# A change to a kernel

A Trainium2 kernel in raw Bass. Each change is traced through the code before it is run; then its result is given, and at the end why.

## The inputs

From the reference program:

~~~python
kernel_name = 'mk_gnn_resnorm_d4_gnn_r64_5759e9'
~~~

The reference program's inputs, by name, type and shape:

~~~text
x: float32 [100000, 32]
src: int32 [25000]
dst: int32 [25000]
edge_attr3_2x32: float32 [25000, 2, 32]
edge_attr_3: float32 [25000, 3]
edge_attr_32: float32 [25000, 32]
edge_weight: float32 [25000]
L0_gnn_w1: float32 [1, 64]
L0_gnn_b1: float32 [64]
L0_gnn_w2: float32 [64, 384]
L0_gnn_b2: float32 [384]
L2_gnn_W1: float32 [96, 64]
L2_gnn_b1: float32 [64]
L2_gnn_W2: float32 [64, 32]
L2_gnn_b2: float32 [32]
L3_gnn_W1: float32 [32, 32]
L3_gnn_b1: float32 [32]
L3_gnn_W2s: float32 [32, 64]
L3_gnn_b2s: float32 [64]
L3_gnn_W2d: float32 [32, 64]
L3_gnn_b2d: float32 [64]
L3_gnn_attn: float32 [1, 2, 32]
~~~

## The kernel

This version passes the check below. Parts that the changes do not touch are left out, as marked.

~~~python
from contextlib import ExitStack
from functools import partial
from math import pi, sqrt
import concourse.bass as bass
from concourse import mybir
N_NODES, FEAT = 100000, 32
N_EDGES = 25000
P = 128
T = -(-N_EDGES // P)
E_PAD = P * T
FULL = N_EDGES // T
EVEN = FULL // 16 * 16
PIECES = [(0, EVEN), (EVEN, FULL)]
REST = N_EDGES - FULL * T
LOG_LO = 7
HI = -(-(N_NODES >> LOG_LO) // 16) * 16
PAD_DST, PAD_NEXT = 131071, 131070
SKIP = 1 << 20
# ... lines 19 to 32 left out
SLOTS = 2
# ... lines 34 to 36 left out
GATHER_CHUNK = 28
CHUNKS = T // GATHER_CHUNK
SHORT_AFTER = 5
HIST_UNITS = GATHER_CHUNK // 2
HIST_SLOTS = HIST_UNITS // 2
# ... lines 42 to 50 left out
D_CHUNKS = N_NODES // (P * D_ROWS)
D_TAIL = N_NODES - D_CHUNKS * P * D_ROWS
TAIL_P, TAIL_ROWS = D_TAIL // 4, 4
NODE_STEPS = 3
# ... lines 55 to 63 stand in the diff
SLACK_HOTS = 30
def gnn_kernel(nc, x, src, dst, r_feat, rel, edge_attr, edge_weight, w1, b1, w2, b2,
               m_w1, m_b1, m_w2, m_b2, g_w1, g_b1, g_w2s, g_b2s, g_w2d, g_b2d, attn, out):
    f32, i32, f16 = mybir.dt.float32, mybir.dt.int32, mybir.dt.float16
    ALU, ACT, AX = mybir.AluOpType, mybir.ActivationFunctionType, mybir.AxisListType.X
    with ExitStack() as ctx:
# ... lines 70 to 75 left out
        pos_table = dram("pos_table", (HI * P, 1))
# ... lines 77 to 113 left out
        dst_i = sb("dst_i", [P, T], i32)
        nxt_i = sb("nxt_i", [P, T], i32)
# ... lines 116 to 118 left out
        dst_f = sb("dst_f", [P, T])
# ... lines 120 to 130 left out
        small = sb("small", [P, 4, T])
        small2 = sb("small2", [P, 4, T])
        idx_short = nxt_i
        idx_next = sb("idx_next", [P, T], i32)
        out_short = sb("out_short", [P, T], i32)
# ... lines 136 to 140 left out
        row_base = sb("row_base", [P, 1])
# ... lines 142 to 144 left out
        ones = sb("ones", [P, 32])
        eps_t, two_eps, three_eps = (sb(name, [P, 1]) for name in ("eps_t", "two_eps", "three_eps"))
        rows = sb("rows", [32, 8, P])
        diag = sb("diag", [P, P])
# ... lines 149 to 153 left out
        end_col = sb("end_col", [P, 32])
# ... lines 155 to 167 left out
        nodes_w = sb("nodes_w", [P, 2 * P])
        nodes_t = sb("nodes_t", [P, P])
        zero_hot = sb("zero_hot", [P, P], f16)
        banks = [ctx.enter_context(nc.psum_tensor(f"bank_{b}", [P, 512], f32)) for b in range(8)]
        loaded_dst, loaded_src, loaded_edges = sem("loaded_dst"), sem("loaded_src"), sem("loaded_edges")
        loaded_w, pads_ready = sem("loaded_w"), sem("pads_ready")
        pool_seq, consts_ready, dve_seq = sem("pool_seq"), sem("consts_ready"), sem("dve_seq")
        src_rows = [sem(f"src_rows_{c}") for c in range(CHUNKS)]
        dst_rows = [sem(f"dst_rows_{c}") for c in range(CHUNKS)]
        pos_rows = sem("pos_rows")
# ... lines 178 to 181 left out
        ends_ready, ends_turned = sem("ends_ready"), sem("ends_turned")
        carry_ready, carry_turned = sem("carry_ready"), sem("carry_turned")
        onehots_ready, onehots_used = sem("onehots_ready"), sem("onehots_used")
        digits_ready, lo_seq, lo_ready = sem("digits_ready"), sem("lo_seq"), sem("lo_ready")
        count_copied, pos_f_ready = sem("count_copied"), sem("pos_f_ready")
        counted, summed = sem("counted"), sem("summed")
        pos_turned, pos_int, pos_stored = sem("pos_turned"), sem("pos_int"), sem("pos_stored")
        weights_folded, cw_done = sem("weights_folded"), sem("cw_done")
        pre_ready, pre_turned = sem("pre_ready"), sem("pre_turned")
        hid_ready, radial_ready, radial_used = sem("hid_ready"), sem("radial_ready"), sem("radial_used")
# ... lines 192 to 212 left out
        quad_rows = [[sem(f"quad_rows_{k}_{s}") for s in range(SLOTS)] for k in (3, 4)]
# ... lines 214 to 218 left out
        msg_mm, msg_out = sem("msg_mm"), sem("msg_out")
        f_centered, f_squared, f_var, f_std = sem("f_centered"), sem("f_squared"), sem("f_var"), sem("f_std")
        prod_used, node_seq, a_weighed = sem("prod_used"), sem("node_seq"), sem("a_weighed")
        a_leaky = sem("a_leaky")
# ... lines 223 to 228 stand in the diff
        cv = carver(work_flat)
        iota16 = cv(P, HI, dt=f16)
        pre = cv(P, SLOTS, 2, HID0 + 1)
        hidT = cv(HID0 + 1, SLOTS, 2 * P)
# ... lines 233 to 238 left out
        cv = carver(A_sum[:].rearrange("p t f -> p (t f)"))
        x_out = cv(P, XP_SLOTS, D_ROWS, FEAT + 1)
        cv = carver(work_flat)
# ... lines 242 to 245 left out
        n_xT = small2[:].rearrange("p a t -> p (a t)")[:, 0:SLOTS * 3 * P].rearrange("p (s w) -> p s w", s=SLOTS)
        cv = carver(A_sum[:].rearrange("p t f -> p (t f)"))
        keys, top, top_i = cv(P, 3, T), cv(P, 3, TOP), cv(P, 3, TOP, dt=i32)
        kept, run, before, run_end, spare = cv(P, T), cv(P, T), cv(P, T), cv(P, T), cv(P, TOP)
        flag = cv(P, TOP)
        short_row_i = dst_f[:].bitcast(i32)
        cv = carver(A_sum[:, 2 * FEW:T, :].rearrange("p t f -> p (t f)"))
        keys2, top2, top2_i = cv(P, 3, FEW), cv(P, 3, FEW2), cv(P, 3, FEW2, dt=i32)
        idx_f, kept2, run2, flag2, row2 = (cv(P, FEW) for _ in range(5))
        bits2, flags2, idx2_new, end2, more2 = cv(P, FEW2, dt=i32), cv(P, FEW2), cv(P, FEW2, dt=i32), cv(P, FEW2), cv(P, FEW2)
        cv = carver(tmp_flat)
# ... lines 257 to 259 left out
        node_words = cv(P, 2 * HI)
        node_count, pos_f = node_words[:, 0:HI], node_words[:, HI:2 * HI]
        pos_t = node_words[:, 0:7 * P].rearrange("p (k l) -> p k l", l=P)
        pos_run, pos_spare = cv(P, HI), cv(P, HI)
        upto, all_ones = cv(P, P), cv(P, P)
        hi_digit, lo_digit, minus_lo = cv(P, T), cv(P, T), cv(P, T)
        cv = carver(work_flat)
# ... lines 267 to 269 left out
        cv = carver(tmp_flat)
# ... lines 271 to 273 left out
        leaky = cv(P, SLOTS, 4, HF)
        first_rows, msgT = cv(P, ENDS, HF), cv(P, GATHER_CHUNK * FEAT)
        cv = carver(r3[:])
        quad_max, alpha = cv(P, SLOTS, 4, HEADS), cv(P, GATHER_CHUNK + ENDS, HEADS)
# ... lines 278 to 288 stand in the diff
        pair_c, pair_d = pair(small2[:, 0:2, :]), pair(small2[:, 2:4, :])
        def flat(ap):
            return ap.rearrange("p a b -> p (a b)")
        def bcast(ap, n):
# ... lines 293 to 297 left out
        def pipeline(eng, *steps, after={}, loop=False):
            lag = len(steps) - 1
            def turn(i, parity):
                for k, step in enumerate(steps):
                    if step is None or isinstance(i, int) and not 0 <= i - k < QUADS:
                        continue
                    step(i - k, (parity - k) % SLOTS)
            i = 0
            while i < QUADS + lag:
                end = min([t for t in after if t >= i] + [QUADS - 1]) + 1
                pairs = (end - i) // 2
                if loop and i > lag and i % 2 == 0 and pairs > 1:
                    with eng.Fori(i // 2, i // 2 + pairs) as pair:
                        turn(pair * 2, 0)
                        turn(pair * 2 + 1, 1)
                    i += 2 * pairs
                else:
                    turn(i, i % 2)
# ... lines 316 to 326 left out
        HOOKS = dict(soft_max=12, exp_scores=13, weights=13, exp_rows=14, normalise=15, turn=16, take_turned=17, product=18,
# ... lines 328 to 338 left out
        def in_turn(*steps):
            for i in range(CHUNKS + len(steps) - 1):
                for k, step in enumerate(steps):
                    if 0 <= i - k < CHUNKS:
                        step(i - k)
        def staggered(*steps):
            for i in range(max(lag + times for _, lag, times in steps)):
# ... lines 346 to 372 left out
        def _(sp):
            sp.wait_ge(pads_ready, 1)
# ... lines 375 to 385 left out
            for a, b in PIECES:
                sp.dma_start(rel_t[a:b], rel[a * T:b * T, :].rearrange(main3, t=T)).then_inc(loaded_edges, 16)
# ... lines 388 to 395 left out
            sp.wait_ge(pads_ready, 2)
# ... lines 397 to 409 left out
            ):
                sp.dma_start(to, of).then_inc(loaded_w, 16)
# ... lines 412 to 425 left out
            sp.wait_ge(pos_int, 1)
            table = pos_table.rearrange("(h l) a -> h (l a)", l=P)
            whole = HI // P
            sp.dma_start(table[0:whole * P, :].rearrange("(k p) l -> p k l", p=P),
                         pos_t[:, 0:whole, :]).then_inc(pos_stored, 16)
            sp.dma_start(table[whole * P:HI, :], pos_t[0:HI - whole * P, whole, :]).then_inc(pos_stored, 16)
# ... lines 432 to 441 left out
            def exchange(k, of, order=range(CHUNKS)):
                for i, c in enumerate(order):
# ... lines 444 to 453 left out
            ahead = [1] + [last + 1 for _, last, _ in NODE_PAIRS[:2]] + [D_CHUNKS // 2]
# ... lines 455 to 484 left out
            def load_rf(q, slot, rest_row):
                sp.wait_ge(a_used, q + 1)
                for a, b in PIECES:
                    sp.dma_start(rf[a:b, slot], edges[a * T:b * T, :].rearrange("(p t) f -> p t f", t=T)
                                 [:, bass.ds(q * 4, 4), :]).then_inc(rf_in[slot], 16)
                sp.dma_start(rf[FULL:P, slot], edges[bass.ds(rest_row, 4), :].rearrange("(p t) f -> p t f", p=1)
# ... lines 491 to 502 left out
            sp.wait_ge(scattered, 16 * T)
        @block.gpsimd
        def _(pool):
            pool.memset(src_i[:], SKIP)
# ... lines 507 to 513 stand in the diff
            pool.memset(gw1[:], 0.0)
            pool.memset(src_wide[:, REST:T, FEAT], float(SKIP))
            pool.memset(A_src[:, REST:T, :], 0.0).then_inc(pads_ready, 1)
            pool.memset(ones[:], 1.0)
            pool.memset(eps_t[:], EPS)
# ... lines 519 to 530 left out
            pool.iota(edge_no, pattern=[[1, T]], base=1, channel_multiplier=T)
            pool.iota(iota16, pattern=[[1, HI]], base=0, channel_multiplier=0,
                      allow_small_or_imprecise_dtypes=True).then_inc(consts_ready, 1)
            node_limit, edge_limit = pool.to_reg(N_NODES - 1), pool.to_reg(E_PAD - 1)
            def gather(column, of, idx, limit, done, columns=range(T), keep=None):
                for t in columns:
                    if keep:
                        keep()
                    pool.indirect_dma_start(
                        out=column(t), out_offset=None, in_=of,
                        in_offset=bass.IndirectOffsetOnAxis(ap=idx[:, t:t + 1], axis=0),
                        bounds_check=limit, oob_is_err=False).then_inc(done(t), 16)
            pool.wait_ge(loaded_src, 48)
            pool.wait_ge(pads_ready, 2)
            issued = {"hist": 0, "radial": 0}
            def keep_to_histogram():
# ... lines 547 to 549 left out
                if k % 4 == 0 and need > 0:
                    pool.wait_ge(onehots_used, min(need, T // 2) + HIST_SLOTS)
            def keep_to_radial():
                issued["radial"] += 1
                k = issued["radial"]
                need = min(int(0.37 * k) - SLACK_PAIRS, PAIRS_CAP)
                if k % 4 == 0 and need > 0:
                    pool.wait_ge(prod_used, need + SLOTS)
# ... lines 558 to 564 stand in the diff
            pool.wait_ge(loaded_dst, 96)
            pool.wait_ge(zeros_stored, 80)
            gather_dst(range(DST_FIRST * GATHER_CHUNK), keep_to_histogram)
            pool.wait_ge(pos_stored, 32)
            gather(lambda t: pos_x[:, t:t + 1], pos_table, src_i, node_limit, lambda t: pos_rows, range(plain),
# ... lines 570 to 572 left out
            gather(lambda t: src_wide[:, t, :], x_pos, src_i, node_limit, lambda t: src_rows[t // GATHER_CHUNK],
                   range(plain, T), keep=keep_to_radial)
            gather_dst(range(DST_FIRST * GATHER_CHUNK, T), keep_to_radial)
# ... lines 576 to 608 left out
            def take_short(column, of, idx):
                return lambda t: pool.indirect_dma_start(
                    out=column(t), out_offset=None, in_=of,
                    in_offset=bass.IndirectOffsetOnAxis(ap=idx[:, t:t + 1], axis=0),
                    bounds_check=edge_limit, oob_is_err=False)
            def put_short(of, idx, column):
                return lambda t: pool.indirect_dma_start(
                    out=of, out_offset=bass.IndirectOffsetOnAxis(ap=idx[:, t:t + 1], axis=0),
# ... lines 617 to 621 left out
            first_out = put_short(edge_sums, out_short, lambda t: A_sum[:, t, :])
# ... lines 623 to 652 left out
            for i, c in enumerate(LAST_ORDER):
                pool.wait_ge(final_ready, i + 1)
                for t in range(c * GATHER_CHUNK, (c + 1) * GATHER_CHUNK):
                    pool.indirect_dma_start(
                        out=out, out_offset=bass.IndirectOffsetOnAxis(ap=out_i[:, t:t + 1], axis=0),
# ... lines 658 to 660 left out
        def _(act):
            done = {"root": 0, "square": 0, "norm": 0}
            def next_root(scale, bias=None):
                done["root"] += 1
                act.wait_ge(var_ready, done["root"])
                nc.scalar.activation(std[:], stat[:], ACT.Sqrt, scale=scale,
                                     bias=bias[:] if bias else 0.0).then_inc(std_ready, 1)
# ... lines 668 to 678 left out
            def norm(of):
                in_turn(*norm_steps(of))
            def next_square(of):
                done["square"] += 1
# ... lines 683 to 690 stand in the diff
                    slot = k % HIST_SLOTS
                    act.wait_ge(onehots_used, i * HIST_UNITS + (k + 1))
                    t = bass.ds(i * GATHER_CHUNK + (2 * k + 1), 1)
                    far = lo_far[:, slot, :]
                    nc.scalar.activation(far, iota16[:, 0:P], ACT.Abs, bias=minus_lo[:, t]).then_inc(lo_seq, 1)
# ... lines 696 to 703 stand in the diff
                act.wait_ge(x_loaded[c % X_SLOTS], 16 * (c // X_SLOTS + 1))
                if c == 0:
                    act.wait_ge(counted, 1)
                    act.wait_ge(node_pos_in, 32)
                if c >= XP_SLOTS:
                    act.wait_ge(x_stored[c % XP_SLOTS], 16 * (c // XP_SLOTS))
# ... lines 710 to 715 stand in the diff
                act.wait_ge(radial_ready, u + 1)
                nc.scalar.activation(hidT[:, slot, :], banks[slot][0:HID0 + 1, 0:2 * P], ACT.Relu,
                                     bias=b1col[:]).then_inc(hid_ready, 1)
                if copies and u % PAIRS_PER_COPY == 1:
                    copy_x(copies.pop(0))
            norm(A_dst)
            next_root(1.0)
# ... lines 723 to 742 left out
            def node_norms(c):
# ... lines 744 to 749 left out
                def node_square(half):
                    rows = slice(half * (n_rows // 2), (half + 1) * (n_rows // 2))
# ... lines 752 to 760 left out
            def nodes(first, last_pair, tail):
# ... lines 762 to 765 left out
                for i in range(len(units) + 1):
# ... lines 767 to 770 left out
                    if norms:
                        norms.pop(0)()
# ... lines 773 to 777 left out
            next_root(1.0)
# ... lines 779 to 788 left out
            def bring_src(q, slot):
                act.wait_ge(quad_rows[0][slot], q * 32 + (64 - 32 * slot))
                act.wait_ge(e_turned, q + 1)
                nc.scalar.copy(cat[:, slot, :, 0:32], A_src[:, bass.ds(q * 4, 4), :]).then_inc(e_cat, 1)
# ... lines 793 to 831 left out
            def exp_all():
                act.wait_ge(exp_req, 1)
                nc.scalar.activation(small2[:, 0:2, :], small2[:, 0:2, :], ACT.Exp).then_inc(exp_done, 1)
# ... lines 835 to 859 left out
            def columns_of(c):
                return slice(c * GATHER_CHUNK, (c + 1) * GATHER_CHUNK)
            first, early = slice(0, ENDS), range(EARLY)
# ... lines 863 to 903 left out
        def _(pe):
            def turn(out_ap, in_ap, n):
                return nc.tensor.transpose(out_ap, in_ap, ident[0:n, 0:n])
            seams = {"n": 0}
            def seam(width):
                seams["n"] += 1
                pe.wait_ge(ends_ready, 3 + seams["n"])
                turn(banks[6][0:width, 0:P], end_col[:, 0:width], P).then_inc(ends_turned, 1)
# ... lines 912 to 927 stand in the diff
                nc.tensor.matmul(banks[6 + h][:, 0:half], zero_hot[:], iota16[:, 0:half], start=True, stop=False)
            pe.sem_inc(onehots_used, HIST_SLOTS)
            for i in range(T // GATHER_CHUNK):
                for k in range(HIST_UNITS):
                    slot = k % HIST_SLOTS
                    pe.wait_ge(onehots_ready, i * HIST_UNITS + (k + 1))
                    pe.wait_ge(lo_ready, i * HIST_UNITS + (k + 1))
                    for j in range(2):
                        for h in range(2):
                            last = nc.tensor.matmul(banks[6 + h][:, 0:half], lo_hot[:, 2 * slot + j, :],
                                                    hi_hot[:, 2 * slot + j, h * half:(h + 1) * half],
                                                    start=False, stop=False)
                    last.then_inc(onehots_used, 1)
            for h in range(2):
                last = nc.tensor.matmul(banks[6 + h][:, 0:half], zero_hot[:], iota16[:, 0:half], start=False, stop=True)
            last.then_inc(counted, 1)
            pe.wait_ge(count_copied, 1)
            for h in range(2):
                of = node_count[:, h * half:(h + 1) * half]
                nc.tensor.matmul(banks[2 + h][:, 0:half], upto, of, start=True, stop=True)
                last = nc.tensor.matmul(banks[4 + h][:, 0:half], all_ones, of, start=True, stop=True)
            last.then_inc(summed, 1)
            pe.wait_ge(pos_f_ready, 1)
            for k in range(7):
# ... lines 952 to 957 stand in the diff
            def turn_pre(u, slot):
                pe.wait_ge(pre_ready, u + 1)
                pe.wait_ge(hid_ready, u + 1)
                for j in range(2):
                    last = turn(banks[slot][0:HID0 + 1, j * P:(j + 1) * P], pre[:, slot, j, :], P)
# ... lines 963 to 965 left out
            def radial_pair(i):
                for slot in range(SLOTS):
                    u = i * 2 + slot
                    pe.wait_ge(hid_ready, u + (1 + SLOTS))
# ... lines 970 to 979 left out
            turn(banks[6][0:1, P:2 * P], most_edges[:], P)
            turn(banks[6][0:1, 0:P], spare[:, 0:1], P).then_inc(count_turned, 1)
            for i in range(SHORT_AFTER * GATHER_CHUNK // 4, QUADS):
                radial_pair(i)
            seam(32)
            pe.sem_inc(n_mm, SLOTS)
            pe.sem_inc(n_turned, SLOTS * D_UNITS)
            def nodes(c, half, slot, parts, n_rows):
                pe.wait_ge(n_loaded[slot], half * 16 + 16)
                units = node_units(slot, n_rows)
                def turn_rows(j, s, nr):
                    pe.wait_ge(n_xt, c * D_UNITS + (j + 1))
                    for k in range(nr // 4):
                        r = j * UNIT_ROWS + 4 * k
                        last = turn(banks[s][:, k * parts:(k + 1) * parts],
# ... lines 995 to 997 left out
                for j, s, nr in units:
# ... lines 999 to 1003 left out
                    for k in range(nr // 4):
                        for w in range(2):
                            last = nc.tensor.matmul(banks[2 + 2 * w + s][0:parts, k * P:(k + 1) * P],
                                                    n_xT[:, s, k * parts:(k + 1) * parts],
                                                    nodes_w[:, w * P:(w + 1) * P], start=True, stop=True)
                    last.then_inc(n_mm, 1)
            for first, last_pair, tail in NODE_PAIRS:
                node_chunks(pe, nodes, first, last_pair, tail)
                if not tail:
                    seam(32)
                if first == 0:
                    pe.wait_ge(count_ready, 2)
                    turn(banks[6][0:1, 0:P], end_col[:, 0:1], P).then_inc(count_turned, 1)
            seam(32)
# ... lines 1018 to 1097 left out
        def _(v):
            ends_reg = []
            count = {"norm": 0, "seq": 0, "root": 0, "square": 0, "ends": 0, "turned": 0, "carry": 0}
            def step(ins):
                count["seq"] += 1
                ins.then_inc(dve_seq, 1)
                v.wait_ge(dve_seq, count["seq"])
            def done(ins, s, n):
                ins.then_inc(s, 1)
                v.wait_ge(s, n)
            def tt(o, a, b, op):
                return v.tensor_tensor(out=o, in0=a, in1=b, op=op)
            def ts(o, a, s1, op0, s2=None, op1=None):
                if op1 is None:
                    return v.tensor_scalar(o, a, s1, None, op0)
                return v.tensor_scalar(o, a, s1, s2, op0, op1)
            def stt(o, a, s, b, op0, op1):
                return v.scalar_tensor_tensor(out=o, in0=a, scalar=s, in1=b, op0=op0, op1=op1)
# ... lines 1116 to 1146 left out
            def seam(to, width, state_row, carry_row, mask, op0, op1, first, back=False, columns=None):
                e = 0 if back else to.shape[1] - 1
                count["ends"] += 1
                done(v.tensor_copy(end_col[:, 0:width], to[:, e, :]), ends_ready, count["ends"])
                v.wait_ge(ends_turned, count["ends"])
                w = slice(0, width)
                flip = slice(None, None, -1) if back else slice(None)
                step(v.tensor_tensor_scan(out=seam_state[w, flip], data0=rows[w, state_row, flip],
                                          data1=banks[6][w, 0:P][:, flip], initial=first, op0=op0, op1=op1))
                edge = P - 1 if back else 0
                step(v.memset(seam_shift[w, edge:edge + 1], first))
                count["carry"] += 1
                if back:
                    ins = tt(seam_shift[w, 0:P - 1], seam_state[w, 1:P], rows[w, carry_row, 0:P - 1], op0)
                else:
                    ins = tt(seam_shift[w, 1:P], seam_state[w, 0:P - 1], rows[w, carry_row, 1:P], op0)
                done(ins, carry_ready, count["carry"])
                v.wait_ge(carry_turned, count["carry"])
                step(v.tensor_copy(carry[:, w], banks[7][:, w]))
                def add_carry(at):
                    for f in range(width):
                        last = stt(to[:, at, f], mask[:, at], carry[:, f:f + 1], to[:, at, f], op0, op1)
                    step(last)
                def add_carry_few(at):
                    by_mask = carried[:, :, w]
                    step(tt(by_mask, bcast(mask[:, at], width), mid(carry[:, w], ENDS), op0))
                    step(tt(to[:, at, :], to[:, at, :], by_mask, op1))
                if columns:
                    return (add_carry_few if columns.stop - columns.start == ENDS else add_carry)(columns)
                columns = to.shape[1]
                before_it = dict(count)
                with v.If(ends_reg[0] > ENDS):
                    add_carry(slice(0, columns))
                    v.sem_inc(dve_seq, 1)
                count.update(before_it)
                with v.Else():
                    add_carry_few(slice(columns - ENDS, columns) if back else slice(0, ENDS))
            def scan(to, of, mask, op0, op1, first, back=False):
                flip = slice(None, None, -1) if back else slice(None)
                for f in range(of.shape[2]):
                    last = v.tensor_tensor_scan(out=to[:, flip, f], data0=mask[:, 0:of.shape[1]][:, flip], data1=of[:, flip, f],
                                                initial=first, op0=op0, op1=op1)
                return last
            def sums(to, of):
                step(scan(to, of, same, ALU.mult, ALU.add, 0.0))
                seam(to, of.shape[2], 0, 1, in_first, ALU.mult, ALU.add, 0.0)
            def maxima(to, of):
                step(scan(to, of, same_pen, ALU.add, ALU.max, -BIG))
                seam(to, of.shape[2], 2, 3, in_first_pen, ALU.add, ALU.max, -BIG)
            def spread(to, of, tmp):
                step(tt(tmp[:], of[:], bcast(is_last[:], of.shape[2]), ALU.mult))
                step(scan(to, tmp, not_last, ALU.mult, ALU.add, 0.0, back=True))
                seam(to, of.shape[2], 4, 5, in_final, ALU.mult, ALU.add, 0.0, back=True)
            v.memset(A_dst[:], 0.0).then_inc(gather_ok, 1)
            v.wait_ge(pads_ready, 2)
            v.wait_ge(consts_ready, 1)
            v.wait_ge(loaded_dst, 96)
# ... lines 1204 to 1209 stand in the diff
            step(ts(same_pen[:], same[:], -1.0, ALU.add, BIG, ALU.mult))
            step(ts(in_first[:], dst_f[:], dst_f[:, 0:1], ALU.is_equal))
            step(ts(in_first_pen[:], in_first[:], -1.0, ALU.add, BIG, ALU.mult))
            step(ts(stat[:], dst_f[:], float(N_NODES), ALU.is_lt))
            step(ts(in_final[:], dst_f[:], dst_f[:, T - 1:T], ALU.is_equal))
            step(tt(in_final[:], in_final[:], stat[:], ALU.mult))
            step(ts(stat[:], dst_f[:], float(-SKIP), ALU.add))
            step(tt(stat[:], stat[:], is_last[:], ALU.mult))
            step(ts(out_i[:], stat[:], float(SKIP), ALU.add))
            for k, e in enumerate((T - 1, 0)):
                count["ends"] += 1
                done(ts(diag[:], ident[:], dst_f[:, e:e + 1], ALU.mult), ends_ready, count["ends"])
                v.wait_ge(ends_turned, count["ends"])
# ... lines 1223 to 1225 left out
            step(tt(rows[:, 0, 1:P], last_row[:, 0:P - 1], last_row[:, 1:P], ALU.is_equal))
            step(tt(rows[:, 1, 1:P], last_row[:, 0:P - 1], first_row[:, 1:P], ALU.is_equal))
            step(ts(rows[:, 2:4, :], rows[:, 0:2, :], -1.0, ALU.add, BIG, ALU.mult))
            step(tt(rows[:, 5, 0:P - 1], last_row[:, 0:P - 1], first_row[:, 1:P], ALU.is_equal))
            step(tt(rows[:, 4, :], last_row, first_row, ALU.is_equal))
            step(tt(rows[:, 4, :], rows[:, 4, :], rows[:, 5, :], ALU.mult))
            total(end_col[:, 2:3], in_first[:])
            step(total(end_col[:, 3:4], in_final[:]))
            count["ends"] += 1
            done(tt(end_col[:, 0:1], end_col[:, 2:3], end_col[:, 3:4], ALU.max), ends_ready, count["ends"])
            v.wait_ge(ends_turned, count["ends"])
            step(total(end_col[0:1, 1:2], banks[6][0:1, 0:P], ALU.max))
            step(v.tensor_copy(n_ends[:], end_col[0:1, 1:2]))
# ... lines 1239 to 1245 left out
            step(ts(std[:], dst_f[:], float(N_NODES), ALU.is_lt))
# ... lines 1247 to 1249 left out
            step(tt(rel_sq, rel_t, rel_t, ALU.mult))
            root(total(stat[:], rel_sq))
            for to, of in ((0, 1), (1, 2), (2, 0), (3, 1), (4, 2)):
                ins = tt(unit[:, :, to], rel_t[:, :, of], std[:], ALU.mult)
            step(ins)
            v.wait_ge(loaded_w, 16 * N_WEIGHT_LOADS)
# ... lines 1256 to 1265 left out
            step(stt(w2fold[:, 256:320], three[:, :, 0], NORM1 * Y0 / sqrt(3), w2fold[:, 256:320], ALU.mult, ALU.add))
            step(tt(gw2[HF:HF + 1, HF:2 * HF], gw2[HF:HF + 1, HF:2 * HF], gtmp[HF:HF + 1, :], ALU.add))
            d = slice(32, 64)
# ... lines 1269 to 1271 left out
            step(v.memset(nodes_t[:], 0.0))
            for k in range(4):
                q = slice(32 * k, 32 * k + 32)
                ins = v.memset(nodes_t[q, q], 1.0 / FEAT)
            step(ins)
            step(tt(nodes_w[:, 0:P], ident[:], nodes_t[:], ALU.subtract))
            done(tt(nodes_t[:], ident[:], gw1[:], ALU.add), weights_folded, 1)
            v.wait_ge(cw_done, 1)
            done(v.tensor_copy(nodes_t[:], banks[4][:, 0:P]), weights_folded, 2)
            v.wait_ge(cw_done, 2)
            step(v.tensor_copy(nodes_w[:, P:2 * P], banks[5][:, 0:P]))
            for w, n in ((gw1, P), (gw3, HF + 1)):
                step(total(end_col[0:n, 0:1], w[0:n, :]))
                step(ts(end_col[0:n, 0:1], end_col[0:n, 0:1], -1.0 / FEAT, ALU.mult))
                if w is gw3:
                    step(ts(gw3[:], gw3[:], end_col[0:n, 0:1], ALU.add))
                else:
                    for k in range(4):
                        q = slice(32 * k, 32 * k + 32)
                        ins = ts(gw1[q, q], gw1[q, q], end_col[q, 0:1], ALU.add)
                    step(ins)
# ... lines 1293 to 1331 stand in the diff
            def scan1(to, of, mask, back=False):
                flip = slice(None, None, -1) if back else slice(None)
# ... lines 1334 to 1340 stand in the diff
                v.tensor_copy(spare[:, 0:plain], pos_x[:, 0:plain])
                step(v.tensor_copy(spare[:, plain:T], src_wide[:, plain:T, FEAT]))
                v.tensor_copy(pos_i[:], spare[:, 0:T])
                step(ts(kept, spare[:, 0:T], SKIP / 2, ALU.is_lt))
# ... lines 1345 to 1349 left out
                step(tt(key[0], key[0], spare[:, 0:T], ALU.subtract))
                step(scan1(run, kept, same))
                step(ts(flag[:, 0:T], run, 1.0, ALU.is_equal))
                step(ts(key[1], deg, 2.0, ALU.mult))
                step(tt(key[1], key[1], flag[:, 0:T], ALU.add))
                step(stt(key[1], left, 65536.0, key[1], ALU.mult, ALU.add))
# ... lines 1356 to 1358 left out
                step(ts(spare[:, 0:T], left, -1.0, ALU.mult, float(T), ALU.add))
                step(tt(flag[:, 0:T], flag[:, 0:T], spare[:, 0:T], ALU.mult))
                step(scan1(run_end, flag[:, 0:T], before, back=True))
                step(stt(key[2], left, 256.0, run_end, ALU.mult, ALU.add))
# ... lines 1363 to 1365 left out
                step(ts(spare[:, 0:T], spare[:, 0:T], row_base[:], ALU.add, float(-1 - SKIP), ALU.add))
                step(ts(flag[:, 0:T], run, 0.0, ALU.is_gt))
                step(tt(spare[:, 0:T], spare[:, 0:T], flag[:, 0:T], ALU.mult))
                step(ts(short_row_i, spare[:, 0:T], float(SKIP), ALU.add))
# ... lines 1370 to 1376 left out
                def take_top(r):
                    at = slice(8 * r, 8 * r + 8)
# ... lines 1379 to 1393 left out
                own = slice(0, T)
                step(ts(keys[:, 0, :].bitcast(i32), top_i[:, 0, own], 32767, ALU.bitwise_and))
                ts(idx_short[:], keys[:, 0, :].bitcast(i32), -1.0, ALU.mult, 32767.0, ALU.add)
                step(ts(spare.bitcast(i32), top_i[:, 1, :], 1, ALU.bitwise_and))
# ... lines 1398 to 1400 left out
                ts(in_first_short[:], run, 1.0, ALU.is_equal)
                step(ts(keys[:, 0, :].bitcast(i32), top_i[:, 1, own], 1, ALU.arith_shift_right))
                step(ts(keys[:, 0, :].bitcast(i32), keys[:, 0, :].bitcast(i32), 32767, ALU.bitwise_and))
# ... lines 1404 to 1476 left out
            v.memset(msg_wide[:, :, FEAT].bitcast(i32), SKIP).then_inc(gather_ok, 1)
# ... lines 1478 to 1491 left out
            def nodes(c, half, slot, parts, n_rows):
# ... lines 1493 to 1506 left out
                halves = [slice(half * (n_rows // 2), (half + 1) * (n_rows // 2)) for half in range(2)]
# ... lines 1508 to 1576 left out
            def use_short_list():
# ... lines 1578 to 1585 left out
                v.memset(msg_wide[:, :, FEAT].bitcast(i32), SKIP).then_inc(gather_ok, 1)
                done(v.tensor_copy(stat[:], dinv2[:]), table_ready, parts_until(1))
            def use_second_list():
# ... lines 1589 to 1592 left out
                v.memset(msg_wide[:, few, FEAT].bitcast(i32), SKIP).then_inc(gather_ok, 1)
# ... lines 1594 to 1761 left out
            def forward(to, of, mask, lo, hi, op0, op1, first):
                for h in range(HEADS):
                    so_far = to[:, lo - 1, h:h + 1] if lo else first
                    last = v.tensor_tensor_scan(out=to[:, lo:hi, h], data0=mask[:, lo:hi], data1=of[:, lo:hi, h],
                                                initial=so_far, op0=op0, op1=op1)
                step(last)
            def backward(to, of, lo, hi):
                tmp = win_tmp[:, 0:hi - lo, :]
                step(tt(tmp, of[:, lo:hi, :], bcast(is_last[:, lo:hi], HEADS), ALU.mult))
                for h in range(HEADS):
                    last = v.tensor_tensor_scan(out=to[:, ::-1, h], data0=not_last[:, lo:hi][:, ::-1], data1=tmp[:, ::-1, h],
                                                initial=of[:, hi - 1, h:h + 1] if hi < T else 0.0, op0=ALU.mult, op1=ALU.add)
# ... lines 1774 to 1784 left out
            def add_up(columns, n):
                v.wait_ge(msg_out, n)
                for f in range(FEAT):
                    so_far = A_sum[:, columns.start - 1, f:f + 1] if columns.start else 0.0
                    last = v.tensor_tensor_scan(out=A_sum[:, columns, f], data0=same[:, columns], data1=A_msg[:, columns, f],
                                                initial=so_far, op0=ALU.mult, op1=ALU.add)
# ... lines 1791 to 1793 left out
            def soft_max(c):
# ... lines 1795 to 1799 left out
                tt(pair_c[:, lo:hi, :], pair_a[:, lo:hi, :], win_to[:, 0:hi - lo, :], ALU.subtract).then_inc(exp_req, 1)
# ... lines 1801 to 1820 left out
            def last_weights():
# ... lines 1822 to 1827 left out
                tt(pair_c[:, first_last:T, :], pair_a[:, first_last:T, :], of_all[:, 2 * ENDS:, :],
                   ALU.subtract).then_inc(exp_req, 1)
# ... lines 1830 to 1846 left out
            def pass_seam():
                count["ends"] += 1
                count["carry"] += 1
                v.sem_inc(ends_ready, 1)
# ... lines 1851 to 1927 left out
~~~

## The check

Each version is built for the chip and then run in the instruction-level simulator with its race detector on. The run must end, and the outputs must be finite and agree with the reference within bounds. A version can fail by a data race, a semaphore race, a deadlock, NaN or inf, wrong values, a read of memory that it has not written, or a refusal by the build. The simulator fills memory that was never written with NaN and refuses most reads of bytes that still belong to an earlier tile. The race detector takes semaphore waits and drains, with what follows from them, as order. Queue order serves between TensorE's matmuls and transposes, except in the row-tile case below; on another engine it does not order a compute instruction's write after an earlier compute instruction's read, whatever the distance. It also counts as data races, when nothing orders them, two engines on one PSUM bank and 32-partition quadrant, reads included; two matmuls from different row tiles of one tiling mode into one bank and quadrant; and two Pool instructions in which different Q7 cores both read or both write the same 16 partitions, the cores being counted from each operand's start partition. A wait on an engine's compute instruction covers its earlier compute instructions. Most reads of SBUF or PSUM bytes last written under another tensor's name are refused, padding included.

## Change 1, to the kernel above

~~~diff
--- before.py
+++ after.py
@@ -55,9 +55,10 @@
 N_WEIGHT_LOADS = 20
 UNIT_ROWS = 12
 D_UNITS = D_ROWS // UNIT_ROWS
-PLAIN = 2
+PLAIN = 1.5
 X_SLOTS, XP_SLOTS = 2, 3
-DST_FIRST = 2
+DST_FIRST = 3
+COPIES_FIRST = (4, 2)
 PAIRS_PER_COPY = 2
 QUADS_AHEAD = 8
 SLACK_PAIRS, PAIRS_CAP = 14, 84
@@ -223,6 +224,7 @@
         final_ready, scattered = sem("final_ready"), sem("scattered")
         cv = carver(msg_words[:, 0:T * FEAT])
         hi_hot = cv(P, HIST_SLOTS * 2, HI, dt=f16)
+        rel_t = cv(P, T, 3)
         cv = carver(A_sum[:].rearrange("p t f -> p (t f)"))
         lo_hot = cv(P, HIST_SLOTS * 2, P, dt=f16)
         lo_far = cv(P, HIST_SLOTS, P, dt=f16)
@@ -278,11 +280,11 @@
         cv = carver(dinv[:])
         win_to, win_tmp = cv(P, WINDOW, HEADS), cv(P, WINDOW, HEADS)
         edge_no = small2[:, 0, :].bitcast(i32)
-        pos_x = dst_f
+        pos_x = out_short[:].bitcast(f32)
         node_pos = small[:].rearrange("p a t -> p (a t)")
         def triple(ap):
             return ap.rearrange("p a t -> p (a t)").rearrange("p (t a) -> p t a", a=3)
-        rel_t, rel_sq = triple(small[:, 0:3, :]), triple(small2[:, 1:4, :])
+        rel_sq = triple(small2[:, 1:4, :])
         def pair(ap):
             return ap.rearrange("p a t -> p (a t)").rearrange("p (t h) -> p t h", h=HEADS)
         pair_a, pair_b = pair(small[:, 0:2, :]), pair(small[:, 2:4, :])
@@ -507,7 +509,7 @@
             pool.memset(dst_i[:], PAD_DST)
             pool.memset(nxt_i[:], PAD_NEXT)
             pool.memset(ew[:], 0.0)
-            pool.memset(small[:], 1.0).then_inc(pads_ready, 1)
+            pool.memset(rel_t, 1.0).then_inc(pads_ready, 1)
             pool.memset(w1rep[:], 0.0)
             pool.memset(b1col[:], 1.0)
             pool.memset(gw2[:], 0.0)
@@ -558,7 +560,7 @@
             def gather_dst(columns, keep):
                 gather(lambda t: A_dst[:, t, :], x, dst_i, node_limit, lambda t: dst_rows[t // GATHER_CHUNK], columns,
                        keep=keep)
-            plain = PLAIN * GATHER_CHUNK
+            plain = int(PLAIN * GATHER_CHUNK)
             assert plain <= REST
             gather(lambda t: A_src[:, t, :], x, src_i, node_limit, lambda t: src_rows[t // GATHER_CHUNK], range(plain),
                    keep=keep_to_histogram)
@@ -683,8 +685,6 @@
                 act.wait_ge(centered, done["square"])
                 nc.scalar.activation(A_sum[:], of[:], ACT.Square).then_inc(squared, 1)
             act.wait_ge(consts_ready, 1)
-            next_root(1.0)
-            next_root(1.0)
             act.wait_ge(digits_ready, 1)
             for i in range(T // GATHER_CHUNK):
                 for k in range(HIST_UNITS):
@@ -696,8 +696,6 @@
                     act.wait_ge(lo_seq, i * HIST_UNITS + (k + 1))
                     nc.scalar.activation(lo_hot[:, 2 * slot + 1, :], far, ACT.Relu, scale=-1.0,
                                          bias=ones[:, 0:1]).then_inc(lo_ready, 1)
-            act.wait_ge(loaded_w, 16 * N_WEIGHT_LOADS)
-            act.sem_inc(hid_ready, SLOTS)
             def copy_x(c):
                 parts, n_rows = (P, D_ROWS) if c < D_CHUNKS else (TAIL_P, TAIL_ROWS)
                 to = x_out[0:parts, c % XP_SLOTS, 0:n_rows, :]
@@ -710,6 +708,14 @@
                 nc.scalar.copy(to[:, :, FEAT], node_pos[0:parts, c * D_ROWS:c * D_ROWS + n_rows])
                 nc.scalar.copy(to[:, :, 0:FEAT], x_in[0:parts, c % X_SLOTS, 0:n_rows, :]).then_inc(x_copied, 1)
             copies = list(range(D_CHUNKS + 1))
+            for _ in range(COPIES_FIRST[0]):
+                copy_x(copies.pop(0))
+            next_root(1.0)
+            next_root(1.0)
+            for _ in range(COPIES_FIRST[1]):
+                copy_x(copies.pop(0))
+            act.wait_ge(loaded_w, 16 * N_WEIGHT_LOADS)
+            act.sem_inc(hid_ready, SLOTS)
             for u in range(T // 2):
                 slot = u % SLOTS
                 act.wait_ge(pre_turned, u + (1 + SLOTS))
@@ -912,16 +918,6 @@
                 pe.wait_ge(carry_ready, seams["n"])
                 turn(banks[7][:, 0:width], seam_shift[0:width, :], width).then_inc(carry_turned, 1)
             pe.wait_ge(consts_ready, 1)
-            for k in range(2):
-                pe.wait_ge(ends_ready, k + 1)
-                nc.tensor.matmul(banks[6 + k][0:32, 0:P], ones[:], diag[:], start=True, stop=True).then_inc(ends_turned, 1)
-            pe.wait_ge(ends_ready, 3)
-            turn(banks[6][0:1, 0:P], end_col[:, 0:1], P).then_inc(ends_turned, 1)
-            seam(1)
-            seam(1)
-            for k in range(2):
-                pe.wait_ge(weights_folded, k + 1)
-                nc.tensor.matmul(banks[4 + k][:, 0:P], nodes_t[:], nodes_w[:, 0:P], start=True, stop=True).then_inc(cw_done, 1)
             half = HI // 2
             pe.wait_ge(digits_ready, 1)
             for h in range(2):
@@ -952,6 +948,16 @@
                 n = min(P, HI - k * P)
                 last = turn(banks[4 + k // 4][0:n, (k % 4) * P:(k % 4 + 1) * P], pos_f[:, k * P:k * P + n], P)
             last.then_inc(pos_turned, 1)
+            for k in range(2):
+                pe.wait_ge(ends_ready, k + 1)
+                nc.tensor.matmul(banks[6 + k][0:32, 0:P], ones[:], diag[:], start=True, stop=True).then_inc(ends_turned, 1)
+            pe.wait_ge(ends_ready, 3)
+            turn(banks[6][0:1, 0:P], end_col[:, 0:1], P).then_inc(ends_turned, 1)
+            seam(1)
+            seam(1)
+            for k in range(2):
+                pe.wait_ge(weights_folded, k + 1)
+                nc.tensor.matmul(banks[4 + k][:, 0:P], nodes_t[:], nodes_w[:, 0:P], start=True, stop=True).then_inc(cw_done, 1)
             pe.sem_inc(pre_turned, SLOTS)
             pe.sem_inc(radial_ready, SLOTS)
             pe.wait_ge(pos_int, 1)
@@ -1204,6 +1210,39 @@
             step(v.tensor_copy(dst_f[:], dst_i[:]))
             step(v.tensor_copy(stat[:], nxt_i[:]))
             step(tt(is_last[:], dst_f[:], stat[:], ALU.not_equal))
+            step(ts(row_base[:], edge_no[:, 0:1], -1.0, ALU.add))
+            step(ts(nxt_i[:], dst_i[:], LOG_LO, ALU.arith_shift_right))
+            step(v.tensor_copy(hi_digit, nxt_i[:]))
+            step(ts(nxt_i[:], dst_i[:], P - 1, ALU.bitwise_and))
+            v.tensor_copy(lo_digit, nxt_i[:])
+            done(ts(minus_lo, nxt_i[:], -1.0, ALU.mult), digits_ready, 1)
+            for i in range(T // GATHER_CHUNK):
+                for k in range(HIST_UNITS):
+                    slot = k % HIST_SLOTS
+                    v.wait_ge(onehots_used, i * HIST_UNITS + (k + 1))
+                    t = [bass.ds(i * GATHER_CHUNK + (2 * k + j), 1) for j in range(2)]
+                    ts(lo_hot[:, 2 * slot, :], iota16[:, 0:P], lo_digit[:, t[0]], ALU.is_equal)
+                    ts(hi_hot[:, 2 * slot, :], iota16, hi_digit[:, t[0]], ALU.is_equal)
+                    ts(hi_hot[:, 2 * slot + 1, :], iota16, hi_digit[:, t[1]], ALU.is_equal).then_inc(onehots_ready, 1)
+            halves = [slice(h * HI // 2, (h + 1) * HI // 2) for h in range(2)]
+            v.wait_ge(counted, 1)
+            v.memset(pos_spare, 1.0)
+            v.tensor_copy(node_count[:, halves[0]], banks[6][:, 0:HI // 2])
+            done(v.tensor_copy(node_count[:, halves[1]], banks[7][:, 0:HI // 2]), count_copied, 1)
+            v.wait_ge(summed, 1)
+            for h, at in enumerate(halves):
+                before_h = pos_run[:, at.start - 1:at.start] if h else 0.0
+                step(v.tensor_tensor_scan(out=pos_run[:, at], data0=pos_spare[:, at], data1=banks[4 + h][:, 0:HI // 2],
+                                          initial=before_h, op0=ALU.mult, op1=ALU.add))
+            step(ts(pos_spare, node_count, 0.0, ALU.is_equal, float(SKIP), ALU.mult))
+            for h, at in enumerate(halves):
+                step(tt(pos_run[:, at], pos_run[:, at], banks[4 + h][:, 0:HI // 2], ALU.subtract))
+                step(tt(pos_run[:, at], pos_run[:, at], banks[2 + h][:, 0:HI // 2], ALU.add))
+            done(stt(pos_f, pos_run, -1.0, pos_spare, ALU.add, ALU.add), pos_f_ready, 1)
+            v.wait_ge(pos_turned, 1)
+            v.tensor_copy(pos_t[:, 0:4, :].rearrange("p k l -> p (k l)"), banks[4][:, :])
+            v.tensor_copy(pos_t[:, 4:6, :].rearrange("p k l -> p (k l)"), banks[5][:, 0:2 * P])
+            done(v.tensor_copy(pos_t[0:HI - 6 * P, 6, :], banks[5][0:HI - 6 * P, 2 * P:3 * P]), pos_int, 1)
             step(ts(not_last[:], is_last[:], -1.0, ALU.mult, 1.0, ALU.add))
             step(v.memset(same[:, 0:1], 0.0))
             step(tt(same[:, 1:T], dst_f[:, 1:T], dst_f[:, 0:T - 1], ALU.is_equal))
@@ -1293,39 +1332,6 @@
             step(total(end_col[:, 0:1], gb1[:]))
             step(ts(end_col[:, 0:1], end_col[:, 0:1], -1.0 / FEAT, ALU.mult))
             step(ts(gb1c[:], gb1[:], end_col[:, 0:1], ALU.add))
-            step(ts(row_base[:], edge_no[:, 0:1], -1.0, ALU.add))
-            step(ts(nxt_i[:], dst_i[:], LOG_LO, ALU.arith_shift_right))
-            step(v.tensor_copy(hi_digit, nxt_i[:]))
-            step(ts(nxt_i[:], dst_i[:], P - 1, ALU.bitwise_and))
-            v.tensor_copy(lo_digit, nxt_i[:])
-            done(ts(minus_lo, nxt_i[:], -1.0, ALU.mult), digits_ready, 1)
-            for i in range(T // GATHER_CHUNK):
-                for k in range(HIST_UNITS):
-                    slot = k % HIST_SLOTS
-                    v.wait_ge(onehots_used, i * HIST_UNITS + (k + 1))
-                    t = [bass.ds(i * GATHER_CHUNK + (2 * k + j), 1) for j in range(2)]
-                    ts(lo_hot[:, 2 * slot, :], iota16[:, 0:P], lo_digit[:, t[0]], ALU.is_equal)
-                    ts(hi_hot[:, 2 * slot, :], iota16, hi_digit[:, t[0]], ALU.is_equal)
-                    ts(hi_hot[:, 2 * slot + 1, :], iota16, hi_digit[:, t[1]], ALU.is_equal).then_inc(onehots_ready, 1)
-            halves = [slice(h * HI // 2, (h + 1) * HI // 2) for h in range(2)]
-            v.wait_ge(counted, 1)
-            v.memset(pos_spare, 1.0)
-            v.tensor_copy(node_count[:, halves[0]], banks[6][:, 0:HI // 2])
-            done(v.tensor_copy(node_count[:, halves[1]], banks[7][:, 0:HI // 2]), count_copied, 1)
-            v.wait_ge(summed, 1)
-            for h, at in enumerate(halves):
-                before_h = pos_run[:, at.start - 1:at.start] if h else 0.0
-                step(v.tensor_tensor_scan(out=pos_run[:, at], data0=pos_spare[:, at], data1=banks[4 + h][:, 0:HI // 2],
-                                          initial=before_h, op0=ALU.mult, op1=ALU.add))
-            step(ts(pos_spare, node_count, 0.0, ALU.is_equal, float(SKIP), ALU.mult))
-            for h, at in enumerate(halves):
-                step(tt(pos_run[:, at], pos_run[:, at], banks[4 + h][:, 0:HI // 2], ALU.subtract))
-                step(tt(pos_run[:, at], pos_run[:, at], banks[2 + h][:, 0:HI // 2], ALU.add))
-            done(stt(pos_f, pos_run, -1.0, pos_spare, ALU.add, ALU.add), pos_f_ready, 1)
-            v.wait_ge(pos_turned, 1)
-            v.tensor_copy(pos_t[:, 0:4, :].rearrange("p k l -> p (k l)"), banks[4][:, :])
-            v.tensor_copy(pos_t[:, 4:6, :].rearrange("p k l -> p (k l)"), banks[5][:, 0:2 * P])
-            done(v.tensor_copy(pos_t[0:HI - 6 * P, 6, :], banks[5][0:HI - 6 * P, 2 * P:3 * P]), pos_int, 1)
             def prepare(u_next, slot, t):
                 v.wait_ge(pre_turned, u_next + 1)
                 tt(pre[:, slot], mid(w1rep[:], 2), bcast(ew[:, bass.ds(t, 2)], HID0 + 1), ALU.mult).then_inc(pre_ready, 1)
@@ -1334,7 +1340,7 @@
                 return v.tensor_tensor_scan(out=to[:, flip], data0=mask[:, flip], data1=of[:, flip], initial=0.0,
                                             op0=ALU.mult, op1=ALU.add)
             def make_short():
-                plain = PLAIN * GATHER_CHUNK
+                plain = int(PLAIN * GATHER_CHUNK)
                 v.wait_ge(pos_rows, 16 * plain)
                 for c in range(SHORT_AFTER, CHUNKS):
                     v.wait_ge(src_rows[c], 16 * GATHER_CHUNK)
~~~

### Trace

1. Hunks in order.
 - Constants: `PLAIN` 2→1.5, `DST_FIRST` 2→3, new `COPIES_FIRST = (4, 2)`.
 - `rel_t` leaves `small` for a carve of `msg_words` behind `hi_hot`.
 - `pos_x` leaves `dst_f` for `out_short`; `rel_sq` stays in `small2`.
 - Pool memsets `rel_t` instead of `small`; `plain` becomes an int in two places.
 - ScalarE: two `next_root`s move behind the histogram, with four and two `copy_x` calls around the roots, and the `hid_ready` increment moves behind these calls.
 - TensorE: the ends, seams and folding block moves behind the histogram and the position transposes (banks 4 to 7).
 - VectorE: digits, histogram and positions move ahead of `not_last`, `same` and the rest of the setup (`nxt_i`, `row_base`, banks 2 to 7).

2. Does `rel_t` fit? T = 196, so HI = ceil(781/16)*16 = 784, HIST_UNITS = 14 and HIST_SLOTS = 7. `hi_hot` takes 14*784 f16 = 21952 bytes and `rel_t` takes 196*3*4 = 2352, together 24304. The region is 196*32*4 = 25088 bytes. It fits, and the two do not overlap.

3. Who fills `rel_t`? `pool.memset(rel_t, 1.0).then_inc(pads_ready, 1)` comes first, the loads follow `sp.wait_ge(pads_ready, 1)`, and `tt(rel_sq, rel_t, rel_t, ALU.mult)` reads it. The shape is [P, T, 3] as before. The `loaded_edges` wait before that read is in a left-out part. The printed later writes to the message area, `v.memset(msg_wide[:, :, FEAT]...)`, stand far behind the `unit` products on VectorE, with many `step` waits between. The old `rel_t` had to leave `small`: `node_pos` is loaded there after positions are stored, and that now overlaps the `rel_t` reads. The move closes that overlap.

4. Does `small` lose a needed initial value? Its printed early reader is `node_pos`, read after `act.wait_ge(node_pos_in, 32)`. Rows per partition come to 780 plus a tail, against 784 words. The left-out loads fill it.

5. `pos_x = out_short[:].bitcast(f32)`: the gather skips out-of-bounds rows, and `out_short` has no fill. Are any of the first columns padded? plain = int(42.0) = 42. FULL = 25000//196 = 127 and REST = 108, so partition 127 has 108 valid edges; `assert plain <= REST` holds. Every index in columns 0 to 41 is real, so every word is written. `v.wait_ge(pos_rows, 16 * plain)` asks 672 = 42*16, matching the gather's count. Columns 42 to 195 come from `src_wide[:, plain:T, FEAT]`, whose padding from 108 up is set by the SKIP memset. The bytes are under one tensor's name. Results for `out_short` belong to the short list, built from these positions.

6. Why could `dst_f` not serve? Pool's position gather starts after `pos_stored`, which is now reached while VectorE still reads `dst_f` for `same`, `in_first`, `diag`. With `out_short` that clash is absent. `short_row_i` still overwrites `dst_f`, only in `make_short`, behind the setup.

7. Chunk 1 is now split: columns 28 to 41 through `A_src`, 42 to 55 through `src_wide`. Both use `src_rows[t // GATHER_CHUNK]`, so `src_rows[1]` still totals 28*16 = 448, and a wait on the full value covers both kinds. `make_short` waits only for chunks 5 and 6 in printed lines; the waits for 0 to 4 lie in left-out lines, and already had to cover chunks 2 to 4. Whether they also cover chunk 1 is not printed.

8. Pool pacing. The histogram-kept gathers rise from 56+56 to 42+84 = 126. The wait is capped at `min(need, T // 2) + HIST_SLOTS` = 105, and `onehots_used` ends at 7+98 = 105. Reachable. For the radial part, source gathers end at k ≤ 42+154 = 196: int(72.52)-14 = 58, so the wait is prod_used ≥ 60. `make_short` comes after about 35 quads, 70 units by the TensorE loop start, so no circle closes. Later k reaches at most 308, and the cap of 84 applies; those dst gathers are not needed by `make_short`'s printed waits.

9. VectorE order. `nxt_i` is overwritten by the digits: `step(v.tensor_copy(stat[:], nxt_i[:]))` completes before it. `dst_i` is only read. `row_base` needs `edge_no`, covered by `v.wait_ge(consts_ready, 1)`, and `small2[:, 0]` is apart from `rel_sq`. First histogram trip: `onehots_used` ≥ 1 after TensorE's increment by 7. Middle: i=3, k=7 asks 50, when 43 units are used. Last: i=6, k=13 asks 98, when 91 units are used. `digits_ready` precedes all three consumers' loops, and none now waits for setup first.

10. TensorE operands at the earlier time: `zero_hot`, `upto`, `all_ones`, `ident`. `pe.wait_ge(consts_ready, 1)` is still ahead. Their writers are in left-out lines; if on Pool before the final `iota`, that wait covers them. `ident` is used by the position transposes, after `pos_f_ready`.

11. Banks. Ends matmuls rewrite banks 6 and 7 after `ends_ready` 1, which VectorE raises behind its count copies (`count_copied`). Folding rewrites banks 4 and 5 after `weights_folded`, behind the `pos_t` copies. Could the radial code hit a bank still read by setup? The last setup read is `step(v.tensor_copy(nodes_w[:, P:2 * P], banks[5][:, 0:P]))`, and `turn_pre` waits `pre_ready`, raised by `prepare` later on VectorE. The printed order holds: a wait on an engine's compute instruction covers its earlier compute instructions.

12. Deadlock across engines? ScalarE finishes the histogram, then copies 0 to 3. They need `counted`, `node_pos_in`, `x_loaded`, and from c = 3 `x_stored[0]` ≥ 16. All but `counted` and the first two x loads hang on SP after `pos_int`, which VectorE raises before setup. VectorE's `root` then waits for `next_root`, which needs only its `var_ready` and those copies. The two roots stay adjacent in order; copies 4 and 5 follow, then `hid_ready`. TensorE's moved block takes `ends_ready` 1, 2, 3, two seams, then folding, the order VectorE raises them. A `hid_ready` wait in `turn_pre` comes after all. No circle in printed lines.

13. Do early copies hit live memory? `x_out` lies in `A_sum`, over `lo_hot`; copy 0 waits `counted`, after the last matmul. They run beside VectorE's setup, whose `rows`, `diag`, `nodes_t`, `nodes_w` and `end_col` are their own tensors. `pos_t` in `tmp_flat` is read by the store DMA while setup runs; the printed setup writes none of it, though `unit`, `gtmp` and `three` are placed in left-out lines. `unit` already had to survive the histogram, so it cannot overlap `node_words`.

14. Copy count: six early, the rest one per two units in 98 units; `if copies` guards the end. Each pop meets the SP stores in the same order 0, 1, 2, so no index changes.

15. Weighing: no certain fault in the printed lines. The riskiest new access is the unfilled `out_short` read, closed by `assert plain <= REST` and the `pos_rows` wait; the remaining doubt is a race between the overlapped setup and `x_out`, `node_pos` or `pos_t` through left-out placements. The forecast is a pass.

Verdict before the run: it passes the check (chance of passing: 75 in 100).

### Result

The version passed the check.

## Why change 1 passed

A near version failed with a data race:

~~~text
RaceCondition: Single-core race (core 0)
WRITE(dst_f) without proper synchronization with prior op READ(dst_f) which is DVE instruction #328, but this WRITE is only synchronized with DVE instructions through #318. The current op is SDMA packets on SWDGE queue 0 (qPoolDynamic) engines 0,1,2,3,4,5,6,7,8,9,10,11,12,13,14,15 (#126 on engine 0).
[cut]
~~~

From that version to this one:

~~~diff
--- before.py
+++ after.py
@@ -281,5 +281,5 @@
         win_to, win_tmp = cv(P, WINDOW, HEADS), cv(P, WINDOW, HEADS)
         edge_no = small2[:, 0, :].bitcast(i32)
-        pos_x = dst_f
+        pos_x = out_short[:].bitcast(f32)
         node_pos = small[:].rearrange("p a t -> p (a t)")
         def triple(ap):
~~~

The change is easiest to break at the position gather. It moves the position work ahead of the rest of VectorE's setup, so `pos_int` rises earlier. SP's stores follow `sp.wait_ge(pos_int, 1)`, and Pool's gather into `pos_x` follows `pool.wait_ge(pos_stored, 32)`. That chain now covers VectorE only up to the `pos_t` copies. Behind them VectorE still reads `dst_f` for `same`, `in_first`, `stat`, `in_final` and `diag`.

The near version keeps `pos_x = dst_f`. Its message gives the result: the gather's WRITE(dst_f) on qPoolDynamic is ordered only after DVE #318, while DVE #328 still reads `dst_f`. The message does not print which instruction #328 is; it is likely one of those setup reads. In the kernel before the change, the printed reads of `dst_f` in the setup stood ahead of `pos_int`, so the same wait protected them.

`pos_x = out_short[:].bitcast(f32)` takes the gather off `dst_f`. Columns 0 to 41 hold only real edges (`assert plain <= REST`, 42 against 108), so every word read is written first.

The rule, from the check and the message, is that a DMA's write must be synchronised with a compute instruction's prior read of the same bytes. `pos_stored` does not reach the later reads.

On a chip. No chip run of this version is shown, and a pass in the simulator leaves that open.

The trace in hindsight. Step 6 decided it: it named the early `pos_stored`, the later reads of `dst_f`, and why `out_short` avoids the clash, which the near run confirms. The weighing in step 15 ranks the unfilled `out_short` read highest; the near run shows that the `dst_f` overlap of step 6 was the break closest at hand.

Left-out lines carried parts of steps 2 (word size of `msg_words`), 3 (the `loaded_edges` wait), 4 (the `node_pos` loads), 7 (waits for chunks 0 to 4), 10 (constant writers), 12 (SP's loads and stores) and 13 (places of `unit`, `gtmp`, `three`). The pass settles these doubts for the simulator only.

To carry over. When a block that raises a semaphore is moved ahead of other work on its engine, list the reads it used to follow and now precedes, and check every buffer that the released DMA writes against them.
